# Edge-feature graph network followed by three graph-attention layers over sorted edges

A Trainium2 kernel in raw Bass, and a series of changes to it. Each change is traced through the code, then its result is given.

`build` runs `setup`, `histogram`, `sort`, `scan` and `nodes` once, then loops over `project`, `edges` and `finish` in `nc.Fori(0, LAYERS)` with three trips, and ends with `output`. In `edges` the 816 tiles of 128 edges are taken as 34 groups of 24; on the engines that have both parts `skewed` issues part `a` of the next group before part `b` of the current one, with three slots for the buffers indexed by `r`. The tensor engine transposes masks and multiplies into eight PSUM tensors of one bank each, the vector engine forms scores, running maxima and weighted rows, and the scalar engine takes exponentials and writes 127-column windows into `k.acc`; the vector engine joins each window's first column. The sync engine loads rows and the pool engine gathers others by index. Order between engines, and between most dependent instructions of one engine, comes from semaphores whose targets grow with `n = l * NG + g` or with the uses of a slot, and `CREDITS` supplies the counts that the first groups need.

## The inputs

The reference program's inputs, by name, type and shape:

~~~text
x: float32 [3125, 64]
src: int32 [103125]
dst: int32 [103125]
edge_attr_32: float32 [103125, 32]
L0_gnn_u: float32 [16, 1]
L0_gnn_W1: float32 [97, 128]
L0_gnn_b1: float32 [128]
L0_gnn_W2: float32 [128, 64]
L0_gnn_b2: float32 [64]
L1_gnn_W_emb: float32 [32, 64]
L1_gnn_b_emb: float32 [64]
L1_gnn_Wl: float32 [3, 64, 64]
L1_gnn_bl: float32 [3, 64]
L1_gnn_Wr: float32 [3, 64, 64]
L1_gnn_br: float32 [3, 64]
L1_gnn_We: float32 [3, 64, 64]
L1_gnn_att: float32 [3, 64]
L1_gnn_bias: float32 [3, 64]
~~~

## The kernel

This version passes the check below. Parts that the changes do not touch are left out, as marked.

~~~python
from contextlib import ExitStack
from types import SimpleNamespace
import concourse.bass as bass
import concourse.mybir as mybir
F32, BF16, I32, U32 = mybir.dt.float32, mybir.dt.bfloat16, mybir.dt.int32, mybir.dt.uint32
ALU, ACT, AX = mybir.AluOpType, mybir.ActivationFunctionType, mybir.AxisListType
ENG = mybir.EngineType
P = 128
NODES, EDGES = 3125, 103125
EC, C, HID, LAYERS = 32, 64, 128, 3
G = 24
NG = 34
T = G * NG
ROWS = T * P
NT = 25
NPAD = NT * P
ACCW = NPAD + P
LO = 64
HI = NPAD // LO
HL = HI + LO
RW = EC + 1
QUARTERS = 4
STEPS = T // QUARTERS // 4
QROWS = ROWS // QUARTERS
BAT = 8
SC = C + 2
BIG = 1e30
NEG_SLOPE, EPS, DEN_EPS = 0.2, 1e-5, 1e-16
WIN = "node ids lie in [0, 3125]"
def b3(ap, n):
    return ap[:, :, None].to_broadcast([ap.shape[0], ap.shape[1], n])
def rep(ap, n):
    return ap[:, None, :].to_broadcast([ap.shape[0], n, ap.shape[1]])
def alone(eng, k):
    eng.sem_inc(k.passed, 1)
def chain(eng, sem):
    count = [0]
    def run(ins):
        count[0] += 1
        ins.then_inc(sem, 1)
        eng.wait_ge(sem, count[0])
    return run
def setup(nc, k, d):
    with ExitStack() as c:
        def sb(name, shape, dt=F32):
            return c.enter_context(nc.sbuf_tensor(name, shape, dt))
        def sem(name):
            return c.enter_context(nc.semaphore(name))
# ... lines 49 to 61 left out
        base_ps = [c.enter_context(nc.psum_tensor(f"base_ps{h}", [P, 512], F32)) for h in range(2)]
        wc_ps = c.enter_context(nc.psum_tensor("wc_ps", [P, 512], F32))
        wx_ps = c.enter_context(nc.psum_tensor("wx_ps", [P, 512], F32))
        block = c.enter_context(nc.Block())
        @block.sync
        def _(sp):
            sp.dma_start(k.src_i[:], d.src).then_inc(ids_in, 16)
            sp.dma_start(dst_i[:], d.dst).then_inc(ids_in, 16)
            sp.dma_start(dstg_i[:], d.dstg).then_inc(ids_in, 16)
            sp.dma_start(last_i[:], d.dst[P - 1:P, :]).then_inc(ids_in, 16)
            sp.dma_start(k.base_i[:], d.dst[0:1, :]).then_inc(ids_in, 16)
            sp.dma_start(k.x[:], d.x).then_inc(weights_in, 16)
            sp.dma_start(k.w1[0:97, :], d.w1).then_inc(weights_in, 16)
            sp.dma_start(k.w1[97:98, :], d.b1[None, :]).then_inc(weights_in, 16)
            sp.dma_start(k.w2[:], d.w2).then_inc(weights_in, 16)
            sp.dma_start(k.b2[:], d.b2.partition_broadcast(P)).then_inc(weights_in, 16)
            sp.dma_start(k.u[:], d.u[0].partition_broadcast(P)).then_inc(weights_in, 16)
            sp.dma_start(k.att_all[:], d.att.partition_broadcast(P)).then_inc(weights_in, 16)
            sp.dma_start(k.bias_all[:], d.bias.partition_broadcast(P)).then_inc(weights_in, 16)
            sp.dma_start(k.wlr_all[0:C, :, 0:C], d.wl.rearrange("l c n -> c l n")).then_inc(weights_in, 16)
            sp.dma_start(k.wlr_all[0:C, :, C:2 * C], d.wr.rearrange("l c n -> c l n")).then_inc(weights_in, 16)
            sp.dma_start(k.wlr_all[C:C + 1, :, 0:C], d.bl[None]).then_inc(weights_in, 16)
            sp.dma_start(k.wlr_all[C:C + 1, :, C:2 * C], d.br[None]).then_inc(weights_in, 16)
            sp.dma_start(we[:], d.we.rearrange("l c n -> c l n")).then_inc(weights_in, 16)
            sp.wait_ge(zero_ready, 1)
            for q in range(QUARTERS):
                sp.dma_start(emb4[:, EC * q:EC * (q + 1)], d.wembt).then_inc(weights_in, 16)
            sp.dma_start(embx[:, C:C + 1], d.bemb).then_inc(weights_in, 16)
            sp.wait_ge(zero_ready, 2)
            sp.dma_start(d.xr_d[NPAD:NPAD + P, :], k.acc[:, 0:C]).then_inc(zero_out, 16)
            sp.wait_ge(zero_out, 16)
        @block.gpsimd
        def _(pool):
            pool.iota(iota_i[:], [[1, P]], base=0, channel_multiplier=0).then_inc(const_ready, 1)
            pool.memset(embx[:], 0.0).then_inc(zero_ready, 1)
            pool.memset(k.acc[:], 0.0).then_inc(zero_ready, 1)
            pool.memset(k.ident[:], 0.0).then_inc(pool_step, 1)
            pool.memset(k.earlier[:], 1.0).then_inc(pool_step, 1)
# ... lines 100 to 114 left out
            pool.memset(k.ones[:], 1.0).then_inc(const_ready, 1)
            pool.memset(k.sum_rows[:, 0:SC - 1], 1.0).then_inc(const_ready, 1)
            pool.memset(k.hT[:], 1.0).then_inc(const_ready, 1)
            pool.memset(k.bd_all[:], 0.0).then_inc(const_ready, 1)
# ... lines 119 to 158 left out
        def _(pe):
            pe.wait_ge(dstf_ready, 1)
            pe.wait_ge(const_ready, 9)
            for h in range(2):
                mm = pe.matmul(base_ps[h][:, 0:T // 2], k.ones[0:1, 0:P], dst_f[0:1, h * T // 2:(h + 1) * T // 2],
                               start=True, stop=True)
            mm.then_inc(base_ready, 1)
            pe.wait_ge(weights_in, 16 * 18)
            pe.matmul(wc_ps[:, 0:LAYERS * C], emb4[:], we[:].rearrange("p l n -> p (l n)"), start=True, stop=True)
            pe.matmul(wx_ps[0:C + 1, 0:LAYERS * C], embx[:], we[:].rearrange("p l n -> p (l n)"),
                      start=True, stop=True).then_inc(wc_ready, 1)
# ... lines 170 to 172 left out
def histogram(nc, k, d):
    with ExitStack() as c:
        def sb(name, shape, dt=F32):
            return c.enter_context(nc.sbuf_tensor(name, shape, dt))
        def sem(name):
            return c.enter_context(nc.semaphore(name))
# ... lines 179 to 183 left out
        cps = c.enter_context(nc.psum_tensor("counts_ps", [P, 512], F32))
        ops = c.enter_context(nc.psum_tensor("offset_ps", [P, 512], F32))
        block = c.enter_context(nc.Block())
        @block.vector
        def _(dve):
            with dve.Fori(0, NG // 2) as i:
                for u in range(2):
                    dve.wait_ge(oh_used, 2 * i + u + 1)
                    one_hots(nc, dve, k, oh[u], (2 * i + u) * G).then_inc(oh_ready, 1)
            step = chain(dve, dve_step)
            dve.wait_ge(counted, 1)
            step(dve.tensor_copy(counts[:], cps[0:HI, 0:LO]))
            dve.tensor_tensor_scan(upto[:], k.ones[0:HI, 0:LO], counts[:], 0.0, ALU.mult, ALU.add).then_inc(upto_ready, 1)
            dve.wait_ge(upto_ready, 1)
            dve.wait_ge(off_ready, 1)
            step(dve.tensor_tensor(upto[:], upto[:], counts[:], ALU.subtract))
            dve.tensor_scalar(k.count_ring[0][:, 0, :], upto[:], ops[0:HI, 0:1], None, ALU.add).then_inc(table_ready, 1)
            dve.wait_ge(turned, 1)
            dve.tensor_copy(k.start_n[:], ops[:, 64:64 + NT])
            dve.tensor_copy(k.count_n[:], ops[:, 128:128 + NT])
        @block.tensor
        def _(pe):
            pe.matmul(cps[0:HI, 0:LO], k.sum_rows[0:1, SC - 1:SC].to_broadcast([1, HI]),
                      k.ones[0:1, 0:LO], start=True, stop=False, skip_group_check=True)
            pe.sem_inc(oh_used, 2)
            with pe.Fori(0, NG // 2) as i:
                for u in range(2):
                    pe.wait_ge(oh_ready, 2 * i + u + 1)
                    for j in range(G):
                        mm = pe.matmul(cps[0:HI, 0:LO], oh[u][:, j, 0:HI], oh[u][:, j, HI:HL],
                                       start=False, stop=False, skip_group_check=True)
                    mm.then_inc(oh_used, 1)
            pe.wait_ge(oh_used, NG + 2)
            pe.matmul(cps[0:HI, 0:LO], k.sum_rows[0:1, SC - 1:SC].to_broadcast([1, HI]),
                      k.ones[0:1, 0:LO], start=False, stop=True, skip_group_check=True).then_inc(counted, 1)
            pe.wait_ge(upto_ready, 1)
            pe.matmul(ops[0:HI, 0:1], k.upper[:], upto[:, LO - 1:LO], start=True, stop=True).then_inc(off_ready, 1)
            pe.wait_ge(table_in, 32)
            pe.wait_ge(table_ready, 1)
            pe.transpose(ops[:, 64:64 + NT], rows_of[:, 0, :], k.ident[0:NT, 0:NT])
            pe.transpose(ops[:, 128:128 + NT], rows_of[:, 1, :], k.ident[0:NT, 0:NT]).then_inc(turned, 1)
        @block.sync
        def _(sp):
            sp.wait_ge(table_ready, 1)
            sp.dma_start(d.tables[0].rearrange("(h l) -> h l", l=LO), k.count_ring[0][:, 0, :]).then_inc(table_out, 16)
            sp.dma_start(d.tables[1].rearrange("(h l) -> h l", l=LO), counts[:]).then_inc(table_out, 16)
            sp.wait_ge(table_out, 32)
            for m in range(2):
                sp.dma_start(rows_of[:, m, :], d.tables[m].rearrange("(i p) -> i p", p=P)).then_inc(table_in, 16)
def sort(nc, k, d):
    with ExitStack() as c:
        def sb(name, shape, dt=F32):
            return c.enter_context(nc.sbuf_tensor(name, shape, dt))
        def ps(name, dt=F32, n=512):
            return c.enter_context(nc.psum_tensor(name, [P, n], dt))
        def sem(name):
            return c.enter_context(nc.semaphore(name))
# ... lines 241 to 259 left out
        def _(sp):
            with sp.Fori(0, NG // 2) as i:
                for u in range(2):
                    g = 2 * i + u
                    sp.wait_ge(rows_free, g + 1)
                    sp.dma_start(rows[u][:, :, 0:EC], d.attr[:, bass.ds(g * G, G), :]).then_inc(rows_in[u], 16)
        @block.gpsimd
        def _(pool):
            pool.sem_inc(rows_free, 2)
            def both(i, first):
                for u in range(2):
                    pool.wait_ge(place_ready, 2 * i + u + 1)
                    pool.wait_ge(rows_in[u], 16 * (i + 1))
                    alone(pool, k)
                    for j in range(G):
                        if j == BAT and not (first and u == 0):
                            pool.wait_ge(scattered[1 - u], 16 * G * (i + u))
                            pool.sem_inc(rows_free, 1)
                        pool.indirect_dma_start(
                            d.sorted, bass.IndirectOffsetOnAxis(place[u][:, j:j + 1].bitcast(U32), 0),
                            rows[u][:, j, :], None).then_inc(scattered[u], 16)
            both(0, True)
            with pool.Fori(1, NG // 2) as i:
                both(i, False)
            pool.wait_ge(scattered[1], 16 * G * (NG // 2))
# ... lines 285 to 324 left out
        def _(act):
            act.sem_inc(found, 1)
            with act.Fori(0, NG * B3) as b:
                act.wait_ge(hi_turned, b + 1)
                act.wait_ge(found, b + 1)
                act.activation(hi_t[:], hp[0:HI, :].rearrange("p (j n) -> p j n", n=P), ACT.Copy).then_inc(hi_ready, 1)
# ... lines 331 to 363 left out
def scan(nc, k, d):
    R = 3
    W = 4 * P
    with ExitStack() as c:
        def sb(name, shape, dt=F32):
            return c.enter_context(nc.sbuf_tensor(name, shape, dt))
        def ps(name):
            return c.enter_context(nc.psum_tensor(name, [P, W], F32))
        def sem(name):
            return c.enter_context(nc.semaphore(name))
# ... lines 374 to 393 left out
        def _(sp):
            with sp.Fori(0, STEPS // R) as i:
                for r in range(R):
                    n = R * i + r
                    sp.wait_ge(attr_copied, n + 1)
                    sp.wait_ge(src_turned, n + 1)
                    sp.dma_start(rin[r][:, None], src_v[:, bass.ds(n, 1)]).then_inc(loaded[r], 16)
        @block.gpsimd
        def _(pool):
            pool.sem_inc(attr_copied, R)
            with pool.Fori(0, STEPS // R) as i:
                for r in range(R):
                    pool.wait_ge(attr_turned, R * i + r + 1)
                    pool.wait_ge(loaded[r], 16 * (i + 1))
                    alone(pool, k)
                    pool.tensor_copy(attr[r][:].rearrange("p k (g c) -> p g k c", c=EC),
                                     rin[r][:].rearrange("p g (k c) -> p g k c", c=RW)[:, :, :, 0:EC])\
                        .then_inc(attr_copied, 1)
# ... lines 412 to 524 left out
def nodes(nc, k, d):
    NF = 3 * EC + 2
    CH = [range(4 * c, min(4 * c + 4, NT)) for c in range((NT + 3) // 4)]
    with ExitStack() as c:
        def sb(name, shape, dt=F32):
            return c.enter_context(nc.sbuf_tensor(name, shape, dt))
        def ps(name):
            return c.enter_context(nc.psum_tensor(name, [P, 512], F32))
        def sem(name):
            return c.enter_context(nc.semaphore(name))
# ... lines 535 to 552 left out
        def _(sp):
            for g in range(QUARTERS - 1):
                row = (g + 1) * QROWS - 1
                sp.dma_start(seam[:, g, :], d.runs[row, :].partition_broadcast(P)).then_inc(seam_in, 16)
        @block.gpsimd
        def _(pool):
            pool.wait_ge(at_ready, 1)
            for i in range(NT):
                pool.indirect_dma_start(run[:, i, :], None, d.runs,
                                        bass.IndirectOffsetOnAxis(at_i[:, i:i + 1].bitcast(U32), 0)).then_inc(gathered, 16)
# ... lines 563 to 601 left out
        def _(act):
            for n, tiles in enumerate(CH):
                w = len(tiles) * P
                act.wait_ge(ft_turned, n + 1)
                act.activation(ft[n % 2][:, 0:w], ft_ps[0:NF, 0:w], ACT.Copy).then_inc(ft_ready, 1)
                act.wait_ge(h1_done, n + 1)
                act.activation(h1[n % 2][:, 0:w], h1_ps[:, 0:w], ACT.Relu).then_inc(h1_ready, 1)
            act.wait_ge(var_ready, 1)
            act.activation(var[:], var[:], ACT.Sqrt).then_inc(std_ready, 1)
            for n, tiles in enumerate(CH):
                w = len(tiles) * P
                act.wait_ge(x_turned, n + 1)
                act.activation(k.hT[0:C, tiles[0] * P:tiles[0] * P + w], t_ps[0:C, 0:w], ACT.Copy).then_inc(x_copied, 1)
# ... lines 615 to 649 left out
def project(nc, k, d, s, l):
    with ExitStack() as c:
        pp = [c.enter_context(nc.psum_tensor(f"proj_ps{b}", [P, 512], F32)) for b in range(2)]
        CH = [range(4 * n, min(4 * n + 4, NT)) for n in range((NT + 3) // 4)]
        N = len(CH)
        block = c.enter_context(nc.Block())
        @block.scalar
        def _(act):
            act.activation(k.wlr[:], k.wlr_all[:, bass.ds(l, 1), :].rearrange("p a n -> p (a n)"), ACT.Copy).then_inc(s.weights_ready, 1)
            act.activation(k.bd[:], k.bd_all[:, bass.ds(l, 1), :].rearrange("p a n -> p (a n)"), ACT.Copy)
            for n, tiles in enumerate(CH):
                if n % 2:
                    w = len(tiles)
                    act.wait_ge(s.projected, N * l + n + 1)
                    act.activation(k.xlr[:, tiles[0]:tiles[0] + w, :],
                                   pp[1][:, 0:w * P].rearrange("p (i n) -> p i n", n=2 * C), ACT.Copy).then_inc(s.rows_ready_a, 1)
        @block.vector
        def _(dve):
            for to, of in ((k.att, k.att_all), (k.bias, k.bias_all), (k.loop, k.loop_all)):
                dve.tensor_copy(to[:], of[:, bass.ds(l, 1), :].rearrange("p a n -> p (a n)"))
            dve.tensor_copy(k.low[:], k.floor[:, bass.ds(l, 1)])
            for n, tiles in enumerate(CH):
                if n % 2 == 0:
                    w = len(tiles)
                    dve.wait_ge(s.projected, N * l + n + 1)
                    dve.tensor_copy(k.xlr[:, tiles[0]:tiles[0] + w, :],
                                    pp[0][:, 0:w * P].rearrange("p (i n) -> p i n", n=2 * C)).then_inc(s.rows_ready_v, 1)
        @block.tensor
        def _(pe):
            pe.wait_ge(s.weights_ready, l + 1)
            for n, tiles in enumerate(CH):
                if n >= 2:
                    if n % 2:
                        pe.wait_ge(s.rows_ready_a, (N // 2) * l + n // 2)
                    else:
                        pe.wait_ge(s.rows_ready_v, (N - N // 2) * l + n // 2)
                for j, i in enumerate(tiles):
                    mm = pe.matmul(pp[n % 2][:, j * P:(j + 1) * P], k.hT[0:C + 1, i * P:(i + 1) * P], k.wlr[:],
                                   start=True, stop=True, skip_group_check=True)
                mm.then_inc(s.projected, 1)
        @block.sync
        def _(sp):
            for n, tiles in enumerate(CH):
                if n % 2:
                    sp.wait_ge(s.rows_ready_a, (N // 2) * l + n // 2 + 1)
                else:
                    sp.wait_ge(s.rows_ready_v, (N - N // 2) * l + n // 2 + 1)
                t = slice(tiles[0], tiles[-1] + 1)
                for part, to in ((slice(0, C), d.xl_d), (slice(C, 2 * C), d.xr_d[0:NPAD, :])):
                    sp.dma_start(to.rearrange("(i p) n -> p i n", p=P)[:, t, :], k.xlr[:, t, part]).then_inc(s.rows_out, 16)
            sp.wait_ge(s.rows_out, 32 * N * (l + 1))
            alone(sp, k)
def finish(nc, k, d, s, l):
    CH = [range(4 * n, min(4 * n + 4, NT)) for n in range((NT + 3) // 4)]
    N = len(CH)
    with ExitStack() as c:
        def sb(name, shape, dt=F32):
            return c.enter_context(nc.sbuf_tensor(name, shape, dt))
        fp = [c.enter_context(nc.psum_tensor(f"fin_ps{b}", [P, 512], F32)) for b in range(2)]
        tp = [c.enter_context(nc.psum_tensor(f"hT_ps{b}", [P, 512], F32)) for b in range(2)]
# ... lines 710 to 713 left out
        STEPS_F = 15
        @block.tensor
        def _(pe):
            for n, tiles in enumerate(CH):
                if n >= 2:
                    pe.wait_ge(s.sums_copied, N * l + n - 1)
                for j, i in enumerate(tiles):
                    mm = pe.transpose(fp[n % 2][:, j * SC:(j + 1) * SC], k.acc[0:SC, i * P:(i + 1) * P], k.ident[0:SC, 0:SC])
                mm.then_inc(s.sums_turned, 1)
            pe.wait_ge(s.h_ready, l + 1)
            alone(pe, k)
            for n, tiles in enumerate(CH):
                if n >= 2:
                    pe.wait_ge(s.h_copied, N * l + n - 1)
                    alone(pe, k)
                for j, i in enumerate(tiles):
                    mm = pe.transpose(tp[n % 2][0:C, j * P:(j + 1) * P], k.h[:, i, :], k.ident[:])
                mm.then_inc(s.h_turned, 1)
        @block.scalar
        def _(act):
            act.wait_ge(s.pair_ready, l + 1)
            act.activation(w2[:], w2[:], ACT.Exp).then_inc(s.pair_exp, 1)
            for n, tiles in enumerate(CH):
                w = len(tiles) * P
                act.wait_ge(s.h_turned, N * l + n + 1)
                act.activation(k.hT[0:C, tiles[0] * P:tiles[0] * P + w], tp[n % 2][0:C, 0:w], ACT.Copy).then_inc(s.h_copied, 1)
        @block.vector
        def _(dve):
            done = [0]
            def step(ins):
                done[0] += 1
                ins.then_inc(s.finish_step, 1)
                dve.wait_ge(s.finish_step, STEPS_F * l + done[0])
            xl, xr = k.xlr[:, :, 0:C], k.xlr[:, :, C:2 * C]
            step(dve.tensor_tensor(el[:], xl, xr, ALU.add))
# ... lines 749 to 752 left out
            for n, tiles in enumerate(CH):
                w = len(tiles)
                dve.wait_ge(s.sums_turned, N * l + n + 1)
                dve.tensor_copy(sums[:, tiles[0]:tiles[0] + w, :],
                                fp[n % 2][:, 0:w * SC].rearrange("p (i n) -> p i n", n=SC)).then_inc(s.sums_copied, 1)
            dve.wait_ge(s.sums_copied, N * (l + 1))
            shift = sums[:, :, SC - 1]
            step(dve.tensor_tensor(top[:], shift, loop_s[:], ALU.max))
            dve.tensor_tensor(w2[:, 0, :], shift, top[:], ALU.subtract)
            dve.tensor_tensor(w2[:, 1, :], loop_s[:], top[:], ALU.subtract).then_inc(s.pair_ready, 1)
            dve.wait_ge(s.pair_exp, l + 1)
            step(dve.tensor_tensor(den[:], sums[:, :, C], w2[:, 0, :], ALU.mult))
            step(dve.scalar_tensor_tensor(den[:], den[:], DEN_EPS, w2[:, 1, :], ALU.add, ALU.add))
# ... lines 766 to 774 left out
def output(nc, k, d):
    with ExitStack() as c:
        mean, var = (c.enter_context(nc.sbuf_tensor(n, [P, NT], F32)) for n in ("mean_o", "var_o"))
        dve_step, var_ready, std_ready, z_ready, out_done = (
            c.enter_context(nc.semaphore(n)) for n in ("out_dve", "var_o_ready", "std_o_ready", "z_ready", "out_done"))
# ... lines 780 to 782 left out
        def _(dve):
            step = chain(dve, dve_step)
            step(dve.tensor_tensor(k.x[:], k.x[:], k.h[:], ALU.add))
            norm(dve, step, k, k.x, k.h, mean, var, var_ready, std_ready, 1).then_inc(z_ready, 1)
        @block.scalar
        def _(act):
            act.wait_ge(var_ready, 1)
            act.activation(var[:], var[:], ACT.Sqrt).then_inc(std_ready, 1)
        @block.sync
        def _(sp):
            sp.wait_ge(z_ready, 1)
            sp.dma_start(d.out[0:full * P, :].rearrange("(i p) n -> p i n", p=P), k.h[:, 0:full, :]).then_inc(out_done, 16)
            sp.dma_start(d.out[full * P:NODES, :], k.h[0:NODES - full * P, full, :]).then_inc(out_done, 16)
            sp.wait_ge(out_done, 32)
CREDITS = dict(m_evacuated=2, e_used=2, e_ready=9, weighted=3, agg_evacuated=8, joined_all=1, window_done=1)
def edges(nc, k, d, s, l):
    R = 3
    SLOT = [(NG - r + R - 1) // R for r in range(R)]
    HALF = G // 2
    with ExitStack() as c:
        def sb(name, shape, dt=F32):
            return c.enter_context(nc.sbuf_tensor(name, shape, dt))
        def ps(name):
            return c.enter_context(nc.psum_tensor(name, [P, 512], F32))
# ... lines 807 to 820 left out
        rescale = sb("rescale", [SC, G])
        head = sb("head", [SC, G])
        m_ps = [ps(f"m_ps{b}") for b in range(2)]
        e_ps = [ps(f"e_ps{b}") for b in range(2)]
        agg_ps = [ps(f"agg_ps{b}") for b in range(2)]
        s_ps, w_ps = ps("s_ps"), ps("w_ps")
        st = s_ps[0:G, 0:P]
        cin_ps = s_ps[0:G, P:P + 1]
        top_row = w_ps[0:1, 0:G]
        wt_ps, sh_ps, res_ps = w_ps[:, 32:32 + G], w_ps[:, 64:64 + G], s_ps[0:SC, 256:256 + G]
        xr_windows = d.xr_d
        block = c.enter_context(nc.Block())
        def skewed(eng, a, b):
            if a:
                a(0, 0)
            with eng.Fori(0, (NG - 1) // R) as i:
                for r in range(R):
                    if a:
                        a(i + (r + 1) // R, (r + 1) % R)
                    if b:
                        b(i, r)
            if b:
                b((NG - 1) // R, 0)
        def N(i, r):
            return l * NG + i * R + r
# ... lines 846 to 848 left out
        def _(sp):
            def a(i, r):
                g = i * R + r
                for h in range(2):
                    _, base = nc.values_load_multi_w_load_instructions(
                        k.base_i[0:1, bass.ds(g * G + h * HALF, HALF)], engines=[ENG.SP], min_val=0, max_val=NODES,
                        skip_runtime_bounds_check_because=WIN)
                    if h == 0:
                        sp.wait_ge(s.e_ready, N(i, r) * 3 + 3)
                        sp.dma_start(at[r][:], d.attrt[:, bass.ds(g * (G // 4 * P), G // 4 * P)]).then_inc(s.at_in[r], 16)
                    for j in range(HALF):
                        sp.dma_start(xw[r][:, h * HALF + j, :], xr_windows[bass.ds(base[j], P), :]).then_inc(s.xw_in[r], 16)
            skewed(sp, a, None)
        @block.gpsimd
        def _(pool):
            def a(i, r):
                g = i * R + r
                pool.wait_ge(s.weighted, N(i, r) + 1)
                alone(pool, k)
                pool.tensor_copy(idx[r][:], k.src_i[:, bass.ds(g * G, G)]).then_inc(s.idx_ready, 1)
                pool.wait_ge(s.idx_ready, N(i, r) + 1)
                alone(pool, k)
                for j in range(G):
                    pool.indirect_dma_start(xg[r][:, j, :], None, d.xl_d,
                                            bass.IndirectOffsetOnAxis(idx[r][:, j:j + 1].bitcast(U32), 0))\
                        .then_inc(s.gathered[r], 16)
            skewed(pool, a, None)
        @block.vector
        def _(dve):
            def a(i, r):
                g, n = i * R + r, N(i, r)
                dve.wait_ge(s.agg_evacuated, n * 6 + 2)
                dve.tensor_tensor(m[r][:], rep(k.iota[:], G), b3(k.loc[:, bass.ds(g * G, G)], P), ALU.is_equal)\
                    .then_inc(s.m_ready, 1)
                dve.wait_ge(s.gathered[r], (nth(i, r) + 1) * (16 * G))
                for q in range(3):
                    dve.wait_ge(s.e_ready, n * 3 + q + 1 + 9)
                    dve.tensor_tensor(e[:, q * BAT:(q + 1) * BAT, :], e_ps[q % 2][:].rearrange("p (j n) -> p j n", n=C),
                                      xg[r][:, q * BAT:(q + 1) * BAT, :], ALU.add).then_inc(s.e_used, 1)
                dve.wait_ge(s.e_used, n * 3 + 3 + 2)
                dve.scalar_tensor_tensor(e[:], e[:], NEG_SLOPE, e[:], ALU.mult, ALU.max).then_inc(s.e_step, 1)
                dve.wait_ge(s.e_step, n * 2 + 1)
                dve.tensor_tensor(e[:], e[:], rep(k.att[:], G), ALU.mult).then_inc(s.e_step, 1)
                dve.wait_ge(s.e_step, n * 2 + 2)
                dve.tensor_reduce(score[r][:], e[:], AX.X, ALU.add).then_inc(s.score_ready, 1)
            def b(i, r):
                g, n = i * R + r, N(i, r)
                done = [0]
                ids = k.dstg[:, bass.ds(g * P, P)]
                def step(ins):
                    done[0] += 1
                    ins.then_inc(s.b_step, 1)
                    dve.wait_ge(s.b_step, n * 12 + done[0])
                step(dve.tensor_tensor(k.eq[:, 1:P], k.dstg[:, bass.ds(g * P + 1, P - 1)], k.dstg[:, bass.ds(g * P, P - 1)], ALU.is_equal))
                dve.tensor_scalar(bar[:], k.eq[:, 0:P], -1.0, BIG, ALU.add, ALU.mult)
                dve.tensor_scalar(last[:], k.eq[:, 1:P + 1], -1.0, 1.0, ALU.mult, ALU.add)
                step(dve.tensor_scalar(first[:], ids, k.dstg[:, bass.ds(g * P, 1)], -1.0, ALU.is_equal, ALU.add))
                dve.wait_ge(s.scores_turned, n + 1)
                dve.tensor_tensor_scan(run[:], bar[:], st, -BIG, ALU.add, ALU.max).then_inc(s.run_ready, 1)
                step(dve.tensor_copy(crow[:, 0:1], k.carry[:]))
                dve.wait_ge(s.top_turned, n + 1)
                step(dve.tensor_tensor_scan(crow[:, 1:G + 1], k.carry_b[:, bass.ds(g * G, G)], top_row, k.carry[:, 0:1],
                                            ALU.add, ALU.max))
                dve.tensor_tensor(cin_row[:], crow[:, 0:G], k.cont_b[:, bass.ds(g * G, G)], ALU.add).then_inc(s.cin_row_ready, 1)
                dve.tensor_copy(k.carry[:], crow[:, G:G + 1])
                step(dve.tensor_tensor(ends[:], run[:], last[:], ALU.mult))
                step(dve.tensor_tensor_scan(shift[:, ::-1], k.eq[:, 1:P + 1][:, ::-1], ends[:, ::-1], 0.0, ALU.mult, ALU.add))
                dve.wait_ge(s.cin_turned, n + 1)
                step(dve.tensor_copy(cin[:], cin_ps))
                step(dve.tensor_scalar(first[:], first[:], BIG, cin[:, 0:1], ALU.mult, ALU.add))
                step(dve.tensor_tensor(shift[:], shift[:], first[:], ALU.max))
                dve.tensor_tensor(shift_out[:], shift[:], last[:], ALU.mult)
                dve.tensor_tensor(dif[:, P:P + 1], cin[:], shift[:, 0:1], ALU.subtract)
                step(dve.tensor_tensor(dif[:, 0:P], st, shift[:], ALU.subtract))
                dve.sem_inc(s.dif_ready, 1)
                dve.wait_ge(s.weights_done, n + 1)
                step(dve.tensor_scalar(scale_d[:], k.ident[0:G, 0:G], wt[:, P:P + 1], None, ALU.mult))
                dve.sem_inc(s.scale_ready, 1)
                dve.wait_ge(s.weights_turned, n + 1)
                dve.wait_ge(s.agg_evacuated, n * 6 + 8)
                step(dve.tensor_copy(sw[:, :, C:SC], w_ps[:, 32:96].rearrange("p (a j) -> p j a", a=2)[:, 0:G, :]))
                assert done[0] == 12
                dve.tensor_tensor(sw[:, :, 0:C], xg[r][:], b3(sw[:, :, C], C), ALU.mult).then_inc(s.weighted, 1)
                base = []
                for h in range(2):
                    base += nc.values_load_multi_w_load_instructions(
                        k.base_i[0:1, bass.ds(g * G + h * HALF, HALF)], engines=[ENG.DVE], min_val=0, max_val=NODES,
                        skip_runtime_bounds_check_because=WIN)[1]
                for j in range(G):
                    if j % 4 == 0:
                        dve.wait_ge(s.agg_evacuated, n * 6 + j // 4 + 1 + 8)
                    col = k.acc[0:SC, bass.ds(base[j], 1)]
                    dve.scalar_tensor_tensor(col, col, rescale[:, j:j + 1], head[:, j:j + 1], ALU.mult, ALU.add)\
                        .then_inc(s.joined, 1)
                    dve.wait_ge(s.joined, n * G + j + 1)
                dve.sem_inc(s.joined_all, 1)
            skewed(dve, a, b)
        @block.scalar
        def _(act):
            def a(i, r):
                n = N(i, r)
                for b in range(G // 4):
                    if b % 2 == 0:
                        act.wait_ge(s.e_ready, n * 3 + b // 2 + 7)
                    act.wait_ge(s.m_turned, n * 6 + b + 1)
                    act.activation(mt[:, 4 * b:4 * b + 4, :], m_ps[b % 2][:].rearrange("p (j n) -> p j n", n=P), ACT.Copy)\
                        .then_inc(s.m_evacuated, 1)
            def b(i, r):
                g, n = i * R + r, N(i, r)
                act.wait_ge(s.dif_ready, n + 1)
                act.activation(wt[:], dif[:], ACT.Exp).then_inc(s.weights_done, 1)
                act.wait_ge(s.scale_turned, n + 1)
                act.wait_ge(s.joined_all, n + 1)
                act.activation(rescale[:], res_ps, ACT.Copy)
                for h in range(2):
                    _, base = nc.values_load_multi_w_load_instructions(
                        k.base_i[0:1, bass.ds(g * G + h * HALF, HALF)], engines=[ENG.Activation], min_val=0,
                        max_val=NODES, skip_runtime_bounds_check_because=WIN)
                    for q in range(3):
                        b4 = 3 * h + q
                        act.wait_ge(s.agg_ready, n * 6 + b4 + 1)
                        out = agg_ps[b4 % 2]
                        act.activation(head[:, 4 * b4:4 * b4 + 4], out[0:SC, 0:512:P], ACT.Copy)
                        for j in range(4):
                            act.wait_ge(s.window_done, n * G + 4 * b4 + j + 1)
                            alone(act, k)
                            act.activation(k.acc[0:SC, bass.ds(base[4 * q + j] + 1, P - 1)],
                                           out[0:SC, j * P + 1:(j + 1) * P], ACT.Copy).then_inc(s.window_done, 1)
                        act.wait_ge(s.window_done, n * G + 4 * b4 + 5)
                        act.sem_inc(s.agg_evacuated, 1)
            skewed(act, a, b)
        @block.tensor
        def _(pe):
            def turn(r, n, b):
                pe.wait_ge(s.m_evacuated, n * 6 + b + 1)
                for j in range(4):
                    mm = pe.transpose(m_ps[b % 2][:, j * P:(j + 1) * P], m[r][:, 4 * b + j, :], k.ident[:])
                mm.then_inc(s.m_turned, 1)
            def add_up(i, r, q):
                n = N(i, r)
                if q == 0:
                    pe.wait_ge(s.at_in[r], (nth(i, r) + 1) * 16)
                    pe.wait_ge(s.xw_in[r], (nth(i, r) + 1) * (16 * G))
                pe.wait_ge(s.e_used, n * 3 + (2, 1, 3)[q])
                pe.wait_ge(s.m_evacuated, n * 6 + 2 * q + 4)
                out = e_ps[q % 2]
                for h in range(2):
# ... lines 996 to 998 left out
                for j in range(BAT):
                    mm = pe.matmul(out[:, j * C:(j + 1) * C], mt[:, q * BAT + j, :], xw[r][:, q * BAT + j, :],
                                   start=False, stop=(j == BAT - 1), skip_group_check=True)
                mm.then_inc(s.e_ready, 1)
            def a(i, r):
                n = N(i, r)
                pe.wait_ge(s.m_ready, n + 1)
                for b in range(4):
                    turn(r, n, b)
# ... lines 1008 to 1012 left out
            def b(i, r):
                n = N(i, r)
                pe.wait_ge(s.score_ready, n + 1)
                pe.transpose(st, score[r][:], k.ident[:]).then_inc(s.scores_turned, 1)
                pe.wait_ge(s.run_ready, n + 1)
                alone(pe, k)
                pe.transpose(top_row, run[:, P - 1:P], k.ident[0:G, 0:G]).then_inc(s.top_turned, 1)
                pe.wait_ge(s.cin_row_ready, n + 1)
                alone(pe, k)
                pe.matmul(cin_ps, cin_row[:], k.one[0:1, 0:1], start=True, stop=True, skip_group_check=True)\
                    .then_inc(s.cin_turned, 1)
                pe.wait_ge(s.weights_done, n + 1)
                alone(pe, k)
                pe.transpose(wt_ps, wt[:, 0:P], k.ident[0:G, 0:G])
                pe.transpose(sh_ps, shift_out[:], k.ident[0:G, 0:G]).then_inc(s.weights_turned, 1)
                pe.wait_ge(s.scale_ready, n + 1)
                pe.matmul(res_ps, k.sum_rows[:], scale_d[:], start=True, stop=True, skip_group_check=True)\
                    .then_inc(s.scale_turned, 1)
                pe.wait_ge(s.weighted, n + 1 + 3)
                for b4 in range(G // 4):
                    pe.wait_ge(s.agg_evacuated, n * 6 + b4 - 1 + 8)
                    for j in range(4):
                        t = 4 * b4 + j
                        mm = pe.matmul(agg_ps[b4 % 2][0:SC, j * P:(j + 1) * P], sw[:, t, :], m[r][:, t, :],
                                       start=True, stop=True, skip_group_check=True)
                    mm.then_inc(s.agg_ready, 1)
            skewed(pe, a, b)
def build(nc, d):
    with ExitStack() as c:
        k, s = SimpleNamespace(), SimpleNamespace()
        def sb(name, shape, dt=F32):
            return c.enter_context(nc.sbuf_tensor(name, shape, dt))
        def sem(name):
            return c.enter_context(nc.semaphore(name))
        k.src_i, k.base_i = sb("src_i", [P, T], I32), sb("base_i", [1, T], I32)
        k.x, k.h, k.xlr = sb("x", [P, NT, C]), sb("h", [P, NT, C]), sb("xlr", [P, NT, 2 * C])
        k.hT, k.acc = sb("hT", [C + 1, NPAD]), sb("acc", [P, ACCW])
        k.ident, k.iota, k.ones = sb("ident", [P, P]), sb("iota", [P, P]), sb("ones", [P, P])
        k.iota_b = sb("iota_b", [P, LO], BF16)
# ... lines 1052 to 1062 left out
        with ExitStack() as early:
            def sb1(name, shape, dt=F32):
                return early.enter_context(nc.sbuf_tensor(name, shape, dt))
            k.w1, k.w2, k.b2, k.u = sb1("w1", [3 * EC + 2, HID]), sb1("w2", [HID, C]), sb1("b2", [P, C]), sb1("u", [P, 1])
            k.sq, k.spread = sb1("sq", [P, NT, C]), sb1("spread", [QUARTERS, P])
            with ExitStack() as sorting:
                def sb2(name, shape, dt=F32):
                    return sorting.enter_context(nc.sbuf_tensor(name, shape, dt))
                k.hi, k.lo = sb2("hi", [P, T]), sb2("lo", [P, T])
                k.earlier, k.upper = sb2("earlier", [P, P]), sb2("upper", [HI, HI])
                k.count_ring = [sb2(f"count_ring{u}", [HI, G, LO]) for u in range(2)]
                setup(nc, k, d)
                histogram(nc, k, d)
                sort(nc, k, d)
            scan(nc, k, d)
            nodes(nc, k, d)
        for name in ("weights_ready projected rows_ready_a rows_ready_v rows_out sums_turned sums_copied h_ready "
                     "h_turned h_copied pair_ready pair_exp finish_step m_ready m_turned m_evacuated "
                     "e_ready e_used e_step score_ready scores_turned run_ready top_turned cin_row_ready cin_turned "
                     "dif_ready weights_done weights_turned scale_ready scale_turned weighted b_step "
                     "agg_ready agg_evacuated window_done joined joined_all idx_ready").split():
            s.__dict__[name] = sem(name)
        s.at_in, s.xw_in, s.gathered = ([sem(f"{n}{r}") for r in range(3)] for n in ("at_in", "xw_in", "gathered"))
        with nc.Block() as block:
            @block.sync
            def _(sp):
                for name, credit in CREDITS.items():
                    sp.sem_inc(s.__dict__[name], credit)
        with nc.Fori(0, LAYERS) as l:
            project(nc, k, d, s, l)
            edges(nc, k, d, s, l)
            finish(nc, k, d, s, l)
        k.sq = c.enter_context(nc.sbuf_tensor("sq_o", [P, NT, C], F32))
        output(nc, k, d)
def kernel(**inputs):
    import numpy as np
    import concourse.bacc as bacc
# ... lines 1100 to 1108 left out
        src=tiles(a["src"]), dst=tiles(a["dst"]),
        dstg=dst.reshape(NG, G, P).transpose(1, 0, 2).reshape(G, NG * P),
        attr=attr.transpose(1, 0, 2),
        attrt=attr.reshape(T // 4, 4, P, EC).transpose(1, 3, 0, 2).reshape(P, T // 4 * P),
        x=np.pad(a["x"], ((0, NPAD - NODES), (0, 0))).reshape(NT, P, C).transpose(1, 0, 2),
        w1=a["L0_gnn_W1"], b1=a["L0_gnn_b1"], w2=a["L0_gnn_W2"], b2=a["L0_gnn_b2"], u=a["L0_gnn_u"],
        wembt=a["L1_gnn_W_emb"].T, bemb=a["L1_gnn_b_emb"].reshape(C, 1), wl=a["L1_gnn_Wl"], bl=a["L1_gnn_bl"],
        wr=a["L1_gnn_Wr"], br=a["L1_gnn_br"], we=a["L1_gnn_We"], att=a["L1_gnn_att"], bias=a["L1_gnn_bias"])
    arrays = {n: np.ascontiguousarray(v) for n, v in arrays.items()}
    d = SimpleNamespace(**{n: nc.dram_tensor(f"in_{n}", v.shape, mybir.dt.from_np(v.dtype), kind="ExternalInput").ap()
                           for n, v in arrays.items()})
    d.out = nc.dram_tensor("out", (NODES, C), F32, kind="ExternalOutput").ap()
    for name, shape in dict(tables=(2, NPAD), sorted=(ROWS, RW), runs=(ROWS, 2 * EC), xl_d=(NPAD, C),
                            xr_d=(NPAD + P, C)).items():
        d.__dict__[name] = nc.dram_tensor(name, shape, F32).ap()
    build(nc, d)
    r = run_bass_kernel_spmd(nc, [{f"in_{n}": v for n, v in arrays.items()}], core_ids=[0])
    return r.results[0]["out"]
~~~

## The check

Each version is built for the chip and then run in the instruction-level simulator with its race detector on. The run must end, and the outputs must be finite and agree with the reference within bounds. A version can fail by a data race (a PSUM bank conflict among them), a semaphore race, a deadlock, NaN or inf, wrong values, a read of memory that it has not written, or a refusal by the build. The simulator fills memory that was never written with NaN and refuses most reads of bytes that still belong to an earlier tile.

## Change 1, to the kernel above

~~~diff
--- before.py
+++ after.py
@@ -794,7 +794,7 @@
             sp.dma_start(d.out[0:full * P, :].rearrange("(i p) n -> p i n", p=P), k.h[:, 0:full, :]).then_inc(out_done, 16)
             sp.dma_start(d.out[full * P:NODES, :], k.h[0:NODES - full * P, full, :]).then_inc(out_done, 16)
             sp.wait_ge(out_done, 32)
-CREDITS = dict(m_evacuated=2, e_used=2, e_ready=9, weighted=3, agg_evacuated=8, joined_all=1, window_done=1)
+CREDITS = dict(m_evacuated=2, e_used=2, e_ready=9, weighted=3, agg_evacuated=8, joined_all=1)
 def edges(nc, k, d, s, l):
     R = 3
     SLOT = [(NG - r + R - 1) // R for r in range(R)]
@@ -827,7 +827,7 @@
         st = s_ps[0:G, 0:P]
         cin_ps = s_ps[0:G, P:P + 1]
         top_row = w_ps[0:1, 0:G]
-        wt_ps, sh_ps, res_ps = w_ps[:, 32:32 + G], w_ps[:, 64:64 + G], s_ps[0:SC, 256:256 + G]
+        wt_ps, sh_ps, res_ps = w_ps[:, 32:32 + G], w_ps[:, 64:64 + G], w_ps[0:SC, 96:96 + G]
         xr_windows = d.xr_d
         block = c.enter_context(nc.Block())
         def skewed(eng, a, b):
@@ -898,7 +898,7 @@
                 def step(ins):
                     done[0] += 1
                     ins.then_inc(s.b_step, 1)
-                    dve.wait_ge(s.b_step, n * 12 + done[0])
+                    dve.wait_ge(s.b_step, n * 11 + done[0])
                 step(dve.tensor_tensor(k.eq[:, 1:P], k.dstg[:, bass.ds(g * P + 1, P - 1)], k.dstg[:, bass.ds(g * P, P - 1)], ALU.is_equal))
                 dve.tensor_scalar(bar[:], k.eq[:, 0:P], -1.0, BIG, ALU.add, ALU.mult)
                 dve.tensor_scalar(last[:], k.eq[:, 1:P + 1], -1.0, 1.0, ALU.mult, ALU.add)
@@ -923,12 +923,11 @@
                 dve.sem_inc(s.dif_ready, 1)
                 dve.wait_ge(s.weights_done, n + 1)
                 step(dve.tensor_scalar(scale_d[:], k.ident[0:G, 0:G], wt[:, P:P + 1], None, ALU.mult))
+                assert done[0] == 11
                 dve.sem_inc(s.scale_ready, 1)
                 dve.wait_ge(s.weights_turned, n + 1)
                 dve.wait_ge(s.agg_evacuated, n * 6 + 8)
-                step(dve.tensor_copy(sw[:, :, C:SC], w_ps[:, 32:96].rearrange("p (a j) -> p j a", a=2)[:, 0:G, :]))
-                assert done[0] == 12
-                dve.tensor_tensor(sw[:, :, 0:C], xg[r][:], b3(sw[:, :, C], C), ALU.mult).then_inc(s.weighted, 1)
+                dve.tensor_tensor(sw[:, :, 0:C], xg[r][:], b3(wt_ps, C), ALU.mult).then_inc(s.weighted, 1)
                 base = []
                 for h in range(2):
                     base += nc.values_load_multi_w_load_instructions(
@@ -957,6 +956,10 @@
                 g, n = i * R + r, N(i, r)
                 act.wait_ge(s.dif_ready, n + 1)
                 act.activation(wt[:], dif[:], ACT.Exp).then_inc(s.weights_done, 1)
+                act.wait_ge(s.weights_turned, n + 1)
+                act.wait_ge(s.agg_evacuated, n * 6 + 8)
+                act.activation(sw[:, :, C], wt_ps, ACT.Copy)
+                act.activation(sw[:, :, C + 1], sh_ps, ACT.Copy).then_inc(s.extra_ready, 1)
                 act.wait_ge(s.scale_turned, n + 1)
                 act.wait_ge(s.joined_all, n + 1)
                 act.activation(rescale[:], res_ps, ACT.Copy)
@@ -970,12 +973,9 @@
                         out = agg_ps[b4 % 2]
                         act.activation(head[:, 4 * b4:4 * b4 + 4], out[0:SC, 0:512:P], ACT.Copy)
                         for j in range(4):
-                            act.wait_ge(s.window_done, n * G + 4 * b4 + j + 1)
-                            alone(act, k)
-                            act.activation(k.acc[0:SC, bass.ds(base[4 * q + j] + 1, P - 1)],
-                                           out[0:SC, j * P + 1:(j + 1) * P], ACT.Copy).then_inc(s.window_done, 1)
-                        act.wait_ge(s.window_done, n * G + 4 * b4 + 5)
-                        act.sem_inc(s.agg_evacuated, 1)
+                            ins = act.activation(k.acc[0:SC, bass.ds(base[4 * q + j] + 1, P - 1)],
+                                                 out[0:SC, j * P + 1:(j + 1) * P], ACT.Copy)
+                        ins.then_inc(s.agg_evacuated, 1)
             skewed(act, a, b)
         @block.tensor
         def _(pe):
@@ -1029,6 +1029,7 @@
                 pe.matmul(res_ps, k.sum_rows[:], scale_d[:], start=True, stop=True, skip_group_check=True)\
                     .then_inc(s.scale_turned, 1)
                 pe.wait_ge(s.weighted, n + 1 + 3)
+                pe.wait_ge(s.extra_ready, n + 1)
                 for b4 in range(G // 4):
                     pe.wait_ge(s.agg_evacuated, n * 6 + b4 - 1 + 8)
                     for j in range(4):
@@ -1079,8 +1080,8 @@
         for name in ("weights_ready projected rows_ready_a rows_ready_v rows_out sums_turned sums_copied h_ready "
                      "h_turned h_copied pair_ready pair_exp finish_step m_ready m_turned m_evacuated "
                      "e_ready e_used e_step score_ready scores_turned run_ready top_turned cin_row_ready cin_turned "
-                     "dif_ready weights_done weights_turned scale_ready scale_turned weighted b_step "
-                     "agg_ready agg_evacuated window_done joined joined_all idx_ready").split():
+                     "dif_ready weights_done weights_turned scale_ready scale_turned extra_ready weighted b_step "
+                     "agg_ready agg_evacuated joined joined_all idx_ready").split():
             s.__dict__[name] = sem(name)
         s.at_in, s.xw_in, s.gathered = ([sem(f"{n}{r}") for r in range(3)] for n in ("at_in", "xw_in", "gathered"))
         with nc.Block() as block:
~~~

The change moves `res_ps` from `s_ps` into `w_ps`, fills the last two columns of `sw` on the scalar engine under `extra_ready`, removes `window_done`, and counts eleven `b_step` increments per group. Two things are to be checked: whether the matmul into `res_ps` is kept apart from the reads of `wt_ps` and `sh_ps`, and whether overlapping window writes to `k.acc` land in order.

`w_ps` holds 512 F32 values per partition, 2048 bytes, so it is one PSUM bank; `res_ps` at columns 96 to 119 now shares it with `wt_ps` and `sh_ps`. The transposes into those two raise `weights_turned`. The matmul into `res_ps` follows and waits only for `scale_ready`. The scalar engine issues `act.activation(sw[:, :, C], wt_ps, ACT.Copy)` after `weights_turned` and after `agg_evacuated` at `n * 6 + 8`, which in group 0 is the credit alone. It waits for the matmul's own increment, `scale_turned`, only after both copies.

The scalar read and the matmul's write are therefore unordered in partitions 0 to 65. The Trainium skill, page "PSUM — Partial Sum Buffer", says that two engines collide per bank and 32-partition quadrant even at disjoint columns. This is a data race.

The vector engine's read through `b3(wt_ps, C)` is a further unordered access, but the first read of either engine already meets the matmul. The four window copies of one `b4` have also lost every wait between them, so no line orders their overlapping writes; they stand behind the copies into `sw` on the scalar queue, so the bank collision comes first.

Verdict: it fails with a data race.

Result: the version failed with a data race.

~~~text
PsumBankConflict: PSUM bank conflict (core 0): Activation READ(w_ps) and the earlier PE WRITE(w_ps) both use PSUM bank 7, partitions 0-31, and nothing orders them: the earlier instruction is PE instruction #5203 and engine Activation is only synchronized with PE instructions through #5202. Two engines may not access one 2048-byte PSUM bank within the same 32-partition quadrant at the same time, reads included and whether or not their bytes overlap (here partitions 0-65 on PE and 0-127 on Activation): the bank is one single-ported RAM per partition and the hardware does not arbitrate. On trn2 the NEFF runs to completion and NRT reports TRAINIUM_NC_ERROR_TYPE_PSUM_COLLISION (NRT_EXEC_COMPLETED_WITH_ERR, code 1004), a colliding read can return corrupted data and a colliding Activation or DVE write is mostly dropped; measured for every pairing of a PE write, an Activation read or write and a DVE read or write in one block, clean across quadrants and across banks. Order the two with a semaphore wait, or put them on different banks. (neuron-cc's scheduler fences such pairs, in a pass concourse does not run; Tile serializes the accesses to each PSUM bank.)
[cut]
~~~

## Change 2, to the kernel above

~~~diff
--- before.py
+++ after.py
@@ -827,7 +827,7 @@
         st = s_ps[0:G, 0:P]
         cin_ps = s_ps[0:G, P:P + 1]
         top_row = w_ps[0:1, 0:G]
-        wt_ps, sh_ps, res_ps = w_ps[:, 32:32 + G], w_ps[:, 64:64 + G], s_ps[0:SC, 256:256 + G]
+        wt_ps, sh_ps, res_ps = w_ps[:, 32:32 + G], w_ps[:, 64:64 + G], w_ps[0:SC, 96:96 + G]
         xr_windows = d.xr_d
         block = c.enter_context(nc.Block())
         def skewed(eng, a, b):
~~~

The change places `res_ps` at columns 96 to 119 of `w_ps` instead of columns 256 to 279 of `s_ps`. Two things are to be checked: whether the matmul into `res_ps` is ordered against the vector engine's copy from `w_ps` into `sw`, and whether the scalar engine reads `res_ps` into `rescale` before the next group's writes to `w_ps`.

On the tensor engine, part `b` transposes into `wt_ps` and `sh_ps`, raising `weights_turned`, then waits for `scale_ready` and issues the matmul into `res_ps`, which raises `scale_turned`. The vector engine does `dve.sem_inc(s.scale_ready, 1)`, then waits for `weights_turned` at `n + 1` and `agg_evacuated` at `n * 6 + 8`, and copies `w_ps[:, 32:96]` into `sw`. In group 0 the second wait is met by the credit of 8.

So `scale_ready` is raised before the copy, the transposes release the copy, and no line makes the copy wait for `scale_turned` or the matmul wait for the copy. `w_ps` is a single 2048-byte bank, and the two accesses share partitions 0 to 65. Disjoint columns do not help: one bank and quadrant may serve only one engine at a time. The vector read races with the matmul's write.

The next group's first write to `w_ps` waits for `run_ready`, behind the joins of this group. Those wait for `agg_evacuated`, raised only after a wait for `window_done` from an activation that follows the `rescale` copy on the scalar queue, so that place holds. The `rescale` read is also unordered against the copy into `sw`, but it waits for `scale_turned`, so it comes after the matmul.

Verdict: it fails with a data race.

Result: the version failed with a data race.

~~~text
PsumBankConflict: PSUM bank conflict (core 0): DVE READ(w_ps) and the earlier PE WRITE(w_ps) both use PSUM bank 7, partitions 0-31, and nothing orders them: the earlier instruction is PE instruction #5203 and engine DVE is only synchronized with PE instructions through #5202. Two engines may not access one 2048-byte PSUM bank within the same 32-partition quadrant at the same time, reads included and whether or not their bytes overlap (here partitions 0-65 on PE and 0-127 on DVE): the bank is one single-ported RAM per partition and the hardware does not arbitrate. On trn2 the NEFF runs to completion and NRT reports TRAINIUM_NC_ERROR_TYPE_PSUM_COLLISION (NRT_EXEC_COMPLETED_WITH_ERR, code 1004), a colliding read can return corrupted data and a colliding Activation or DVE write is mostly dropped; measured for every pairing of a PE write, an Activation read or write and a DVE read or write in one block, clean across quadrants and across banks. Order the two with a semaphore wait, or put them on different banks. (neuron-cc's scheduler fences such pairs, in a pass concourse does not run; Tile serializes the accesses to each PSUM bank.)
[cut]
~~~

## Change 3, to the kernel above

~~~diff
--- before.py
+++ after.py
@@ -794,7 +794,7 @@
             sp.dma_start(d.out[0:full * P, :].rearrange("(i p) n -> p i n", p=P), k.h[:, 0:full, :]).then_inc(out_done, 16)
             sp.dma_start(d.out[full * P:NODES, :], k.h[0:NODES - full * P, full, :]).then_inc(out_done, 16)
             sp.wait_ge(out_done, 32)
-CREDITS = dict(m_evacuated=2, e_used=2, e_ready=9, weighted=3, agg_evacuated=8, joined_all=1, window_done=1)
+CREDITS = dict(m_evacuated=2, e_used=2, e_ready=9, weighted=3, agg_evacuated=8, joined_all=1)
 def edges(nc, k, d, s, l):
     R = 3
     SLOT = [(NG - r + R - 1) // R for r in range(R)]
@@ -923,12 +923,11 @@
                 dve.sem_inc(s.dif_ready, 1)
                 dve.wait_ge(s.weights_done, n + 1)
                 step(dve.tensor_scalar(scale_d[:], k.ident[0:G, 0:G], wt[:, P:P + 1], None, ALU.mult))
+                assert done[0] == 11
                 dve.sem_inc(s.scale_ready, 1)
                 dve.wait_ge(s.weights_turned, n + 1)
                 dve.wait_ge(s.agg_evacuated, n * 6 + 8)
-                step(dve.tensor_copy(sw[:, :, C:SC], w_ps[:, 32:96].rearrange("p (a j) -> p j a", a=2)[:, 0:G, :]))
-                assert done[0] == 12
-                dve.tensor_tensor(sw[:, :, 0:C], xg[r][:], b3(sw[:, :, C], C), ALU.mult).then_inc(s.weighted, 1)
+                dve.tensor_tensor(sw[:, :, 0:C], xg[r][:], b3(wt_ps, C), ALU.mult).then_inc(s.weighted, 1)
                 base = []
                 for h in range(2):
                     base += nc.values_load_multi_w_load_instructions(
@@ -957,6 +956,10 @@
                 g, n = i * R + r, N(i, r)
                 act.wait_ge(s.dif_ready, n + 1)
                 act.activation(wt[:], dif[:], ACT.Exp).then_inc(s.weights_done, 1)
+                act.wait_ge(s.weights_turned, n + 1)
+                act.wait_ge(s.agg_evacuated, n * 6 + 8)
+                act.activation(sw[:, :, C], wt_ps, ACT.Copy)
+                act.activation(sw[:, :, C + 1], sh_ps, ACT.Copy).then_inc(s.extra_ready, 1)
                 act.wait_ge(s.scale_turned, n + 1)
                 act.wait_ge(s.joined_all, n + 1)
                 act.activation(rescale[:], res_ps, ACT.Copy)
@@ -970,12 +973,9 @@
                         out = agg_ps[b4 % 2]
                         act.activation(head[:, 4 * b4:4 * b4 + 4], out[0:SC, 0:512:P], ACT.Copy)
                         for j in range(4):
-                            act.wait_ge(s.window_done, n * G + 4 * b4 + j + 1)
-                            alone(act, k)
-                            act.activation(k.acc[0:SC, bass.ds(base[4 * q + j] + 1, P - 1)],
-                                           out[0:SC, j * P + 1:(j + 1) * P], ACT.Copy).then_inc(s.window_done, 1)
-                        act.wait_ge(s.window_done, n * G + 4 * b4 + 5)
-                        act.sem_inc(s.agg_evacuated, 1)
+                            ins = act.activation(k.acc[0:SC, bass.ds(base[4 * q + j] + 1, P - 1)],
+                                                 out[0:SC, j * P + 1:(j + 1) * P], ACT.Copy)
+                        ins.then_inc(s.agg_evacuated, 1)
             skewed(act, a, b)
         @block.tensor
         def _(pe):
@@ -1029,6 +1029,7 @@
                 pe.matmul(res_ps, k.sum_rows[:], scale_d[:], start=True, stop=True, skip_group_check=True)\
                     .then_inc(s.scale_turned, 1)
                 pe.wait_ge(s.weighted, n + 1 + 3)
+                pe.wait_ge(s.extra_ready, n + 1)
                 for b4 in range(G // 4):
                     pe.wait_ge(s.agg_evacuated, n * 6 + b4 - 1 + 8)
                     for j in range(4):
@@ -1079,8 +1080,8 @@
         for name in ("weights_ready projected rows_ready_a rows_ready_v rows_out sums_turned sums_copied h_ready "
                      "h_turned h_copied pair_ready pair_exp finish_step m_ready m_turned m_evacuated "
                      "e_ready e_used e_step score_ready scores_turned run_ready top_turned cin_row_ready cin_turned "
-                     "dif_ready weights_done weights_turned scale_ready scale_turned weighted b_step "
-                     "agg_ready agg_evacuated window_done joined joined_all idx_ready").split():
+                     "dif_ready weights_done weights_turned scale_ready scale_turned extra_ready weighted b_step "
+                     "agg_ready agg_evacuated joined joined_all idx_ready").split():
             s.__dict__[name] = sem(name)
         s.at_in, s.xw_in, s.gathered = ([sem(f"{n}{r}") for r in range(3)] for n in ("at_in", "xw_in", "gathered"))
         with nc.Block() as block:
~~~

The change has the scalar engine copy `wt_ps` and `sh_ps` into `sw` under `extra_ready`, lets the vector engine multiply by `wt_ps` directly, and removes `window_done`. Two things are to be checked: whether overlapping scalar-engine window writes to `k.acc` land in order, and whether the `b_step` targets in `step` agree with the number of increments each group makes.

The window copies lose `window_done`: four activations per `b4` are issued with no wait between them, and only the fourth raises `agg_evacuated`. No line orders the completion of overlapping windows among those four. In `step` the target stays `n * 12 + done[0]`, while a group now makes eleven increments. Group 0 asks for 1 to 11 and is served; in group 1 the first call brings the count to 12 and asks for 13, so the vector engine would stop there.

An earlier place decides. In group 0 the scalar engine waits for `weights_turned` at 1 and `agg_evacuated` at 8, then reads `wt_ps` for `sw[:, :, C]`. The vector engine waits for the same two values and reads `wt_ps` in `b3(wt_ps, C)`. Neither waits for the other: `extra_ready` is awaited by the tensor engine, `weighted` by the tensor and pool engines.

Both reads use all 128 partitions of the one bank that is `w_ps`. The Trainium skill, page "PSUM — Partial Sum Buffer", counts a scalar read against a vector read as a collision. These reads precede the first window copy on the scalar queue and part `b` of group 1 on the vector queue, so the data race comes first.

Verdict: it fails with a data race.

Result: the version failed with a data race.

~~~text
PsumBankConflict: PSUM bank conflict (core 0): DVE READ(w_ps) and the earlier Activation READ(w_ps) both use PSUM bank 7, partitions 0-31, and nothing orders them: the earlier instruction is Activation instruction #449 and engine DVE is only synchronized with Activation instructions through #448. Two engines may not access one 2048-byte PSUM bank within the same 32-partition quadrant at the same time, reads included and whether or not their bytes overlap (here partitions 0-127 on Activation and 0-127 on DVE): the bank is one single-ported RAM per partition and the hardware does not arbitrate. On trn2 the NEFF runs to completion and NRT reports TRAINIUM_NC_ERROR_TYPE_PSUM_COLLISION (NRT_EXEC_COMPLETED_WITH_ERR, code 1004), a colliding read can return corrupted data and a colliding Activation or DVE write is mostly dropped; measured for every pairing of a PE write, an Activation read or write and a DVE read or write in one block, clean across quadrants and across banks. Order the two with a semaphore wait, or put them on different banks. (neuron-cc's scheduler fences such pairs, in a pass concourse does not run; Tile serializes the accesses to each PSUM bank.)
[cut]
~~~
